# A change to a kernel

A Trainium2 kernel in Tile for eight cores. Each change is traced through the code before it is run; then its result is given, and at the end why.

## The reference

~~~python
import numpy as np
import jax
import jax.numpy as jnp
def _softmax(x, axis=-1):
    return jax.nn.softmax(x, axis=axis)
def _gelu(x):
    return jax.nn.gelu(x, approximate=True)
def _silu(x):
    return jax.nn.silu(x)
def _sigmoid(x):
    return jax.nn.sigmoid(x)
def _layernorm(x, axis=-1, eps=1e-05):
    m = jnp.mean(x, axis=axis, keepdims=True)
    v = jnp.var(x, axis=axis, keepdims=True)
    return (x - m) / jnp.sqrt(v + eps)
def _scatter_add(tgt, idx, src, axis=0):
    return tgt.at[idx].add(src)
def _segment_sum(src, seg, n):
    return jax.ops.segment_sum(src, seg, n)
kernel_name = 'mk_seq_preln_d1_jaxref_r4_17151c'
def setup_float32(seed: int=0):
    np.random.seed(seed)
    _w = jnp.asarray
    def _L0_attn_setup():
        import jax, jax.numpy as jnp
        import numpy as np
        DIM_MODEL = 512
        DQK = 64
        DV = 64
        NUM_HEADS = 32
        NUM_GROUPS = 8
        H_PER_G = NUM_HEADS // NUM_GROUPS
        ROPE_THETA = 10000.0
        RMS_EPS = 1e-06
        def _rope(x):
            d = x.shape[-1]
            s = x.shape[-2]
            inv_freq = 1.0 / ROPE_THETA ** (jnp.arange(0, d, 2, dtype=jnp.float32) / d)
            ang = jnp.arange(s, dtype=jnp.float32)[:, None] * inv_freq[None, :]
            cos, sin = (jnp.cos(ang), jnp.sin(ang))
            x1, x2 = (x[..., :d // 2], x[..., d // 2:])
            return jnp.concatenate([x1 * cos - x2 * sin, x2 * cos + x1 * sin], axis=-1)
        key = jax.random.key(0)
        k1, k2, k3 = jax.random.split(key, 3)
        b, s = (2, 512)
        concat = NUM_HEADS * DQK + NUM_GROUPS * (DQK + DV)
        x = jax.random.normal(k1, (b, s, DIM_MODEL), dtype=jnp.float32)
        w_in = jax.random.normal(k2, (concat, DIM_MODEL), dtype=jnp.float32) * DIM_MODEL ** (-0.5)
        w_out = jax.random.normal(k3, (DIM_MODEL, NUM_HEADS * DV), dtype=jnp.float32) * (NUM_HEADS * DV) ** (-0.5)
        rms_w = jnp.ones((DIM_MODEL,), dtype=jnp.float32)
        return {'x': x, 'w_in': w_in, 'w_out': w_out, 'rms_w': rms_w}
    _L0_attn_in = _L0_attn_setup()
    def _L0_ffn_setup():
        import jax, jax.numpy as jnp
        import numpy as np
        D_MODEL = 512
        D_EXPERT = 2048
        EPS = 1e-08
        def ternary_quant(w):
            scale = jnp.mean(jnp.abs(w)) + EPS
            q = jnp.clip(jnp.round(w / scale), -1.0, 1.0) * scale
            return w + jax.lax.stop_gradient(q - w)
        key = jax.random.key(0)
        k_x, k_up, k_gate, k_down = jax.random.split(key, 4)
        std_in = 1.0 / np.sqrt(D_MODEL)
        std_exp = 1.0 / np.sqrt(D_EXPERT)
        return {'x': jax.random.normal(k_x, (4, 512, D_MODEL), dtype=jnp.float32), 'W_up': jax.random.normal(k_up, (D_EXPERT, D_MODEL), dtype=jnp.float32) * std_in, 'W_gate': jax.random.normal(k_gate, (D_EXPERT, D_MODEL), dtype=jnp.float32) * std_in, 'W_down': jax.random.normal(k_down, (D_MODEL, D_EXPERT), dtype=jnp.float32) * std_exp}
    _L0_ffn_in = _L0_ffn_setup()
    _d = {'L0_attn_x': _L0_attn_in['x'], 'L0_attn_w_in': _L0_attn_in['w_in'], 'L0_attn_w_out': _L0_attn_in['w_out'], 'L0_attn_rms_w': _L0_attn_in['rms_w'], 'L0_ffn_W_up': _L0_ffn_in['W_up'], 'L0_ffn_W_gate': _L0_ffn_in['W_gate'], 'L0_ffn_W_down': _L0_ffn_in['W_down']}
    _x0 = _d['L0_attn_x']
    _d['L0_attn_x'] = jax.random.normal(jax.random.fold_in(jax.random.key(0), 1), (1, 2048, 512), dtype=_x0.dtype)
    del _x0
    return _d
def reference_float32(L0_attn_x, L0_attn_w_in, L0_attn_w_out, L0_attn_rms_w, L0_ffn_W_up, L0_ffn_W_gate, L0_ffn_W_down):
    def _L0_attn_ref(x, w_in, w_out, rms_w):
        import jax, jax.numpy as jnp
        import numpy as np
        DIM_MODEL = 512
        DQK = 64
        DV = 64
        NUM_HEADS = 32
        NUM_GROUPS = 8
        H_PER_G = NUM_HEADS // NUM_GROUPS
        ROPE_THETA = 10000.0
        RMS_EPS = 1e-06
        def _rope(x):
            d = x.shape[-1]
            s = x.shape[-2]
            inv_freq = 1.0 / ROPE_THETA ** (jnp.arange(0, d, 2, dtype=jnp.float32) / d)
            ang = jnp.arange(s, dtype=jnp.float32)[:, None] * inv_freq[None, :]
            cos, sin = (jnp.cos(ang), jnp.sin(ang))
            x1, x2 = (x[..., :d // 2], x[..., d // 2:])
            return jnp.concatenate([x1 * cos - x2 * sin, x2 * cos + x1 * sin], axis=-1)
        b, s, _ = x.shape
        y = x * jax.lax.rsqrt(jnp.mean(x * x, axis=-1, keepdims=True) + RMS_EPS) * rms_w
        y = jnp.einsum('bsm,cm->bsc', y, w_in)
        cq = NUM_HEADS * DQK
        ck = NUM_GROUPS * DQK
        q, k, v = (y[..., :cq], y[..., cq:cq + ck], y[..., cq + ck:])
        q = q.reshape(b, s, NUM_GROUPS, H_PER_G, DQK).transpose(0, 2, 3, 1, 4)
        k = k.reshape(b, s, NUM_GROUPS, DQK).transpose(0, 2, 1, 3)[:, :, None]
        v = v.reshape(b, s, NUM_GROUPS, DV).transpose(0, 2, 1, 3)[:, :, None]
        q = _rope(q)
        k = _rope(k)
        qk = jnp.einsum('bghsd,bgxpd->bghsp', q, k) * DQK ** (-0.5)
        causal = jnp.tril(jnp.ones((s, s), dtype=bool))
        qk = jnp.where(causal, qk, -jnp.inf)
        attn = jax.nn.softmax(qk, axis=-1)
        o = jnp.einsum('bghsp,bgxpd->bghsd', attn, v)
        o = o.transpose(0, 3, 1, 2, 4).reshape(b, s, NUM_HEADS * DV)
        y = jnp.einsum('bsc,mc->bsm', o, w_out)
        return x + y
    def _L0_ffn_ref(x, W_up, W_gate, W_down):
        import jax, jax.numpy as jnp
        import numpy as np
        D_MODEL = 512
        D_EXPERT = 2048
        EPS = 1e-08
        def ternary_quant(w):
            scale = jnp.mean(jnp.abs(w)) + EPS
            q = jnp.clip(jnp.round(w / scale), -1.0, 1.0) * scale
            return w + jax.lax.stop_gradient(q - w)
        wu = ternary_quant(W_up)
        wg = ternary_quant(W_gate)
        wd = ternary_quant(W_down)
        up = jnp.einsum('bsd,ed->bse', x, wu)
        gate = jnp.einsum('bsd,ed->bse', x, wg)
        hidden = jax.nn.silu(up) * gate
        return jnp.einsum('bse,de->bsd', hidden, wd)
    x = L0_attn_x
    x = x + _L0_attn_ref(_layernorm(x, axis=-1), L0_attn_w_in, L0_attn_w_out, L0_attn_rms_w)
    x = x + _L0_ffn_ref(_layernorm(x, axis=-1), L0_ffn_W_up, L0_ffn_W_gate, L0_ffn_W_down)
    return x
_drawn_inputs = setup_float32
def setup_float32(seed=0):
    import zlib
    import numpy as np
    out = dict(_drawn_inputs(seed))
    spreads = {'L0_attn_rms_w': (1.0, 0.6)}
    factors = {}
    for name, (base, spread) in spreads.items():
        noise = np.random.default_rng([zlib.crc32(name.encode()), seed]).standard_normal(out[name].shape)
        drawn = base * np.exp(spread * noise) if base else spread * noise
        out[name] = jnp.asarray(drawn.astype(out[name].dtype))
    for name, factor in factors.items():
        out[name] = (out[name] * factor).astype(out[name].dtype)
    return out
def setup_inputs():
    return {k: jnp.asarray(v).astype(jnp.bfloat16) for k, v in setup_float32(0).items()}
def reference(**inputs):
    out = reference_float32(**{k: v.astype(jnp.float32) for k, v in inputs.items()})
    return jax.tree.map(lambda v: v.astype(jnp.bfloat16), out)
~~~

## The kernel

This version passes the check below.

~~~python
import numpy as np
from concourse import mybir
import concourse.bass as bass
from concourse.kernels.custom_comms.mesh import tile_mesh_allgather_device, tile_mesh_alltoall_device
F = mybir.ActivationFunctionType
A = mybir.AluOpType
BF = mybir.dt.bfloat16
F32 = mybir.dt.float32
I32 = mybir.dt.int32
X = mybir.AxisListType.X
G = [list(range(8))]
CORES = ("core_a", "core_b", "hbm")
def input_shard_spec():
    return {
        "L0_attn_w_out": (None, CORES),
        "L0_ffn_W_up": (CORES, None),
        "L0_ffn_W_gate": (CORES, None),
        "L0_ffn_W_down": (None, CORES),
    }
def _tables():
    p = np.arange(128) % 64
    b0, b1, i = p // 32, (p // 16) % 2, p % 16
    f = b0 * 16 + i
    inv = 1.0 / 10000.0 ** (2.0 * f / 64.0)
    ang = np.arange(2048, dtype=np.float64)[None, :] * inv[:, None]
    cos = np.cos(ang)
    sin = np.sin(ang) * np.where(b1 == 0, -1.0, 1.0)[:, None]
    rope = np.stack([cos, sin], axis=1).astype(np.float32)
    d = b1 * 32 + b0 * 16 + i
    perm = np.zeros((64, 64), np.float32)
    perm[d[:64], p[:64]] = 1.0
    eye = np.eye(128, dtype=np.float32)
    pq = np.zeros((128, 128), np.float32)
    pq[:64, :64] = perm
    pq[64:, 64:] = perm
    pk = np.eye(128, dtype=np.float32)
    pk[:64, :64] = perm
    k = np.arange(128)[:, None]
    q = np.arange(128)[None, :]
    tri = (q >= k).astype(np.float32)
    misc = np.concatenate([eye, pq, pk, tri], axis=1)
    return rope, misc
def kernel(tc, ins, outs):
    nc = tc.nc
    x = ins["L0_attn_x"][0]
    w_in, w_out, rms = ins["L0_attn_w_in"], ins["L0_attn_w_out"], ins["L0_attn_rms_w"]
    W_up, W_gate, W_down = ins["L0_ffn_W_up"], ins["L0_ffn_W_gate"], ins["L0_ffn_W_down"]
    out = outs[0][0]
    rope_np, misc_np = _tables()
    import ml_dtypes
    rope_d = nc.inline_tensor(rope_np.astype(ml_dtypes.bfloat16), name="rope_tab")
    misc_d = nc.inline_tensor(misc_np.astype(ml_dtypes.bfloat16), name="misc_tab")
    sb = tc.sbuf_pool(name="sb", bufs=1)
    wk = tc.sbuf_pool(name="wk", bufs=2)
    with sb as sb, wk as wk, tc.psum_pool(name="pS", bufs=2) as pS, tc.psum_pool(
        name="pO", bufs=2
    ) as pO, tc.psum_pool(name="pM", bufs=2) as pM:
        woT = sb.tile([128, 8, 2, 512], BF, name="woT")
        x0, y0 = woT[:, 0:4, 0, :], woT[:, 0:4, 1, :]
        ones = sb.tile([128, 128], F32, name="ones")
        nc.vector.memset(ones[:], 1.0)
        warm = sb.tile([128, 1], F32, name="warm")
        nc.scalar.activation(warm[:], ones[:, 0:1], F.Exp)
        for h in range(2):
            eng = nc.scalar if h else nc.sync
            eng.dma_start(
                out=x0[:, 2 * h : 2 * h + 2, :],
                in_=x[256 * h : 256 * h + 256, :].rearrange("(a p) d -> p a d", p=128),
            )
        misc = sb.tile([128, 4, 128], BF, name="misc")
        nc.scalar.dma_start(out=misc[:], in_=misc_d[:, :].rearrange("p (a b) -> p a b", a=4))
        ident, permq, permk, tri = (misc[:, i, :] for i in range(4))
        pid = nc.sync.partition_id()
        xt = sb.tile([128, 2, 512], BF, name="xt")
        wi = sb.tile([128, 3, 512], BF, name="wi")
        rw = sb.tile([128, 4], BF, name="rw")
        nc.sync.dma_start(out=wi[0:64, 2, :], in_=w_in[bass.ds(pid * 64 + 2048, 64), :])
        nc.sync.dma_start(out=wi[64:128, 2, :], in_=w_in[bass.ds(pid * 64 + 2560, 64), :])
        with nc.allow_non_contiguous_dma(reason="512 values"):
            nc.scalar.dma_start(out=rw[:], in_=rms[:].rearrange("(k p) -> p k", p=128))
        nc.sync.dma_start(
            out=wi[:, 0:2, :],
            in_=w_in[bass.ds(pid * 256, 256), :].rearrange("(a p) d -> p a d", p=128),
        )
        for h in range(2):
            nc.sync.dma_start(
                out=xt[64 * h : 64 * h + 64, :, :],
                in_=x.rearrange("(i q) d -> q i d", i=2)[bass.ds(pid * 64 + 512 * h, 64), :, :],
            )
        rope = sb.tile([128, 4, 2, 512], BF, name="rope")
        wu = sb.tile([128, 2, 512], BF, name="wu")
        wg = sb.tile([128, 2, 512], BF, name="wg")
        wd = sb.tile([128, 4, 256], BF, name="wd")
        wo = sb.tile([128, 4, 256], BF, name="wo")
        k2 = sb.tile([128, 8, 128], BF, name="k2")
        vaug = sb.tile([128, 16, 65], BF, name="vaug")
        nc.gpsimd.memset(vaug[:], 1.0)
        st = sb.tile([128, 6, 6], F32, name="st")
        mv = sb.tile([128, 6, 2], F32, name="mv")
        vv = sb.tile([128, 8], F32, name="vv")
        rs = sb.tile([128, 8], F32, name="rs")
        nb = sb.tile([128, 2], F32, name="nb")
        rwf = sb.tile([128, 4], F32, name="rwf")
        xres = sb.tile([128, 2, 512], F32, name="xres")
        xresh = [sb.tile([128, 256], F32, name=f"xresh{i}") for i in range(2)]
        yTo = sb.tile([128, 4, 64, 4], BF, name="yTo")
        yTs = [sb.tile([128, 2, 512, 4], BF, name=f"yT{i}") for i in range(2)]
        def yT(c):
            return yTs[c // 2][:, c % 2, :, :]
        def rsqrt(dst, v, n, p=128, eng=nc.vector):
            h = wk.tile([p, n], I32, tag="rq_h")
            nc.vector.tensor_scalar(h[:], v.bitcast(I32), 1, None, A.arith_shift_right)
            g = wk.tile([p, n], I32, tag="rq_g")
            eng.tensor_scalar(g[:], h[:], -1.0, 1597463007.0, A.mult, A.add)
            cur = g[:].bitcast(F32)
            for it in range(2):
                t = wk.tile([p, n], F32, tag="rq_t")
                if n == 1 and eng is nc.vector:
                    if it == 0:
                        half = wk.tile([p, 1], F32, tag="rq_v")
                        eng.tensor_scalar(half[:], v, -0.5, None, A.mult)
                    eng.scalar_tensor_tensor(t[:], cur, half[:], cur, A.mult, A.mult)
                    nt = wk.tile([p, n], F32, tag="rq_n")
                    o = dst if it == 1 else nt[:]
                    eng.scalar_tensor_tensor(o, t[:], 1.5, cur, A.add, A.mult)
                    cur = o
                    continue
                eng.tensor_tensor(t[:], cur, cur, op=A.mult)
                if eng is nc.vector:
                    eng.scalar_tensor_tensor(t[:], t[:], -0.5, v, A.mult, A.mult)
                else:
                    eng.tensor_tensor(t[:], t[:], v, op=A.mult)
                    eng.tensor_scalar(t[:], t[:], -0.5, 1.5, A.mult, A.add)
                nt = wk.tile([p, n], F32, tag="rq_n")
                o = dst if it == 1 else nt[:]
                if eng is nc.vector:
                    eng.scalar_tensor_tensor(o, t[:], 1.5, cur, A.add, A.mult)
                else:
                    eng.tensor_tensor(o, t[:], cur, op=A.mult)
                cur = o
        def ln_factors(a, b, v, eng):
            for i in range(a, b):
                nc.vector.bn_aggr(mv[:, i, :], st[:, i, :])
            eng.tensor_scalar(vv[:, a:b], mv[:, a:b, 1], 1.0 + 1e-6, 1e-11, A.mult, A.add)
            if v > b:
                eng.tensor_scalar(vv[:, b:v], mv[:, a:b, 1], 1e-5, None, A.add)
            rsqrt(rs[:, a:v], vv[:, a:v], v - a, eng=eng)
        def ln_first():
            for i in range(4):
                nc.vector.bn_stats(st[:, i, :], x0[:, i, :])
            ln_factors(0, 4, 4, nc.vector)
            for i in range(4):
                nc.vector.tensor_scalar(
                    y0[:, i, :], x0[:, i, :], mv[:, i, 0:1], rs[:, i : i + 1], A.subtract, A.mult
                )
            for j in range(2):
                nc.vector.bn_stats(st[:, 4 + j, :], xt[:, j, :])
            ln_factors(4, 6, 8, nc.gpsimd)
            nc.gpsimd.tensor_tensor(nb[:], mv[:, 4:6, 0], rs[:, 4:6], op=A.mult)
            nc.gpsimd.tensor_scalar(nb[:], nb[:], -1.0, None, A.mult)
            for i in range(4):
                pool, tag = (pM, "mm") if i < 2 else (pO, "O")
                pt = pool.tile([128, 4, 128], BF, tag=tag)
                for k in range(4):
                    nc.tensor.transpose(pt[:, k, :], y0[:, i, 128 * k : 128 * k + 128], ident)
                dst = yT(0)[:, 128 * i : 128 * i + 128, :].rearrange("p t k -> p k t")
                nc.scalar.activation(dst, pt[:], F.Copy)
        def warm_up(n, pool=pO, tag="O"):
            junk = pool.tile([128, 512], F32, tag=tag)
            for i in range(n):
                nc.tensor.matmul(
                    junk[:], lhsT=ident, rhs=misc[:].rearrange("p a b -> p (a b)"), start=True, stop=True
                )
        gathered = []
        def ln_own(i):
            y = wk.tile([128, 512], BF, tag="y2")
            nc.scalar.activation(
                y[:], xt[:, i, :], F.Identity, bias=nb[:, i : i + 1], scale=rs[:, 4 + i : 5 + i]
            )
            pt = pM.tile([128, 4, 128], BF, tag="mm")
            for k in range(4):
                nc.tensor.transpose(pt[:, k, :], y[:, 128 * k : 128 * k + 128], ident)
            for c in ((1,) if i == 0 else (2, 3)):
                h = 64 * (c % 2)
                gathered.append(
                    nc.scalar.activation(yTo[:, c, :, :].rearrange("p t k -> p k t"), pt[:, :, h : h + 64], F.Copy)
                )
                tile_mesh_allgather_device(
                    tc,
                    yT(c).rearrange("p (r t) k -> p r t k", r=8),
                    yTo[:, c, :, :],
                    "R p t k -> S p R t k",
                    replica_groups=G,
                    stream="y",
                )
        wqT = sb.tile([128, 4, 256], BF, name="wqT")
        wkvT = sb.tile([128, 4, 3, 64], BF, name="wkvT")
        wvT = wkvT[:, :, 2, :]
        def prep_in():
            nc.scalar.activation(rwf[:], rw[:], F.Copy)
            pk = pS.tile([128, 4, 128], BF, tag="S")
            for k in range(4):
                nc.tensor.transpose(pk[:, k, :], wi[:, 2, 128 * k : 128 * k + 128], permk)
            pq = pS.tile([128, 4, 256], BF, tag="S")
            for k in range(4):
                for a in range(2):
                    nc.tensor.transpose(
                        pq[:, k, 128 * a : 128 * a + 128], wi[:, a, 128 * k : 128 * k + 128], permq
                    )
            for k in range(4):
                nc.scalar.activation(
                    wkvT[:, k, 0:3:2, :],
                    pk[:, k, :].rearrange("p (a b) -> p a b", a=2),
                    F.Copy,
                    scale=rwf[:, k : k + 1],
                )
            nc.scalar.activation(wkvT[:, :, 1, :], wkvT[:, :, 0, :], F.Copy)
            for k in range(4):
                nc.scalar.activation(wqT[:, k, :], pq[:, k, :], F.Copy, scale=rwf[:, k : k + 1])
        def load(t, w):
            nc.sync.dma_start(out=t[:], in_=w[:, :].rearrange("(a p) d -> p a d", p=128))
        nc.sync.dma_start(out=rope[:, 0, :, :], in_=rope_d[:, :, 0:512])
        load(wu, W_up)
        load(wg, W_gate)
        load(wd, W_down)
        for c in range(1, 4):
            nc.sync.dma_start(out=rope[:, c, :, :], in_=rope_d[:, :, 512 * c : 512 * c + 512])
        load(wo, w_out)
        pend = []
        def flush():
            for e in list(pend):
                e.pop(0)()
                if not e:
                    pend.remove(e)
        def drain():
            while pend:
                flush()
        qT = sb.tile([128, 2, 2048], BF, name="qT")
        qS = sb.tile([128, 2, 2048], BF, name="qS")
        swap = [i ^ 16 for i in range(32)]
        def proj(c, m):
            cs = slice(512 * c, 512 * c + 512)
            ps = pM.tile([128, 512], F32, tag="mm")
            for k in range(4):
                w = wkvT[:, k, 0:2, :].rearrange("p a b -> p (a b)") if m == 2 else wqT[:, k, 128 * m : 128 * m + 128]
                nc.tensor.matmul(ps[:], lhsT=w, rhs=yT(c)[:, :, k], start=(k == 0), stop=(k == 3))
            def post():
                raw = wk.tile([128, 512], BF, tag="raw")
                nc.scalar.activation(raw[:], ps[:], F.Copy)
                t1 = wk.tile([128, 512], BF, tag="t1")
                t2 = wk.tile([128, 512], BF, tag="t2")
                on_dve = c == 0 and m == 0
                def rot():
                    sw = wk.tile([128, 512], BF, tag="sw")
                    nc.vector.stream_shuffle(sw[:].bitcast(F32), raw[:].bitcast(F32), swap)
                    nc.vector.tensor_tensor(t1[:], raw[:], rope[:, c, 0, :], op=A.mult)
                    nc.vector.tensor_tensor(t2[:], sw[:], rope[:, c, 1, :], op=A.mult)
                def join():
                    if m == 2:
                        for par in range(2):
                            r = slice(64 * par, 64 * par + 64)
                            v1 = t1[r, :].rearrange("p (a b n) -> p a b n", a=2, b=2)[:, :, par, :]
                            v2 = t2[r, :].rearrange("p (a b n) -> p a b n", a=2, b=2)[:, :, par, :]
                            nc.vector.tensor_tensor(k2[r, 2 * c : 2 * c + 2, :], v1, v2, op=A.add)
                    else:
                        nc.vector.tensor_tensor(qT[:, m, cs], t1[:], t2[:], op=A.add)
                        eng = nc.vector if on_dve else nc.gpsimd
                        eng.tensor_copy(qS[64:128, m, cs], qT[0:64, m, cs])
                        eng.tensor_copy(qS[0:64, m, cs], qT[64:128, m, cs])
                pend.append([rot, join])
            pend.append([post])
            yield 1.05
        def kv(c):
            yield from proj(c, 2)
            yield from vproj(c)
        def vproj(c):
            pv = pM.tile([128, 4, 64], F32, tag="mm")
            for t in range(4):
                for k in range(4):
                    nc.tensor.matmul(
                        pv[:, t, :],
                        lhsT=yT(c)[:, 128 * t : 128 * t + 128, k],
                        rhs=wvT[:, k, :],
                        start=(t == 0 and k == 0),
                        stop=(k == 3),
                        skip_group_check=True,
                    )
            pend.append([lambda: nc.vector.tensor_copy(vaug[:, 4 * c : 4 * c + 4, 0:64], pv[:])])
            yield 0.55
        den = sb.tile([128, 4, 4, 4], F32, name="den")
        NT = (128, 64, 64)
        oT = [[sb.tile([128, 8, n], BF, name=f"oT{i}{p}") for p in range(2)] for i, n in enumerate(NT)]
        oR = [[sb.tile([128, 8, n], BF, name=f"oR{i}{p}") for p in range(2)] for i, n in enumerate(NT)]
        units, groups = [], []
        for c in range(4):
            for hd in range(4):
                u = dict(c=c, hd=hd)
                gs = [[(4 * c, 0, 0), (4 * c + 1, 1, 0), (4 * c + 3, 3, 384)], [(4 * c + 2, 2, 0)]]
                gs += [[(j, 0, 0), (j + 1, 0, 0)] for j in range(0, 4 * c, 2)]
                for i, g in enumerate(gs):
                    groups.append(dict(u=u, g=g, gi=i, first=i == 0, last=i == len(gs) - 1))
                units.append(u)
        osbs = {}
        def row_max(u, ntri, eyef):
            c, hd = u["c"], u["hd"]
            m, hi = hd // 2, hd % 2
            qq = (qS, qT) if hi else (qT, qS)
            nm = wk.tile([128, 4], F32, tag="nm")
            for i in range(4):
                qb = 4 * c + i
                parts = []
                for par in range(2):
                    r = slice(64 * par, 64 * par + 64)
                    pairs = (qb - par) // 2 + 1
                    parts += [(par, r, a, min(a + 4, pairs)) for a in range(0, pairs, 4)]
                pm = wk.tile([128, 4], F32, tag="pm")
                for s_, (par, r, a, b) in enumerate(parts):
                    ps = pM.tile([128, 4, 128], F32, tag="mm")
                    diag = qb % 2 == par and b == qb // 2 + 1
                    nc.tensor.matmul(
                        ps[:, 0 : b - a, :],
                        lhsT=qq[par][r, m, 128 * qb : 128 * qb + 128],
                        rhs=k2[r, a:b, :],
                        start=True,
                        stop=not diag,
                        skip_group_check=True,
                    )
                    if diag:
                        nc.tensor.matmul(
                            ps[:, b - a - 1, :], lhsT=ntri, rhs=ident, start=False, stop=True, skip_group_check=True
                        )
                    nc.vector.tensor_reduce(
                        pm[:, s_ : s_ + 1], ps[:, 0 : b - a, :].rearrange("p a b -> p (a b)"), axis=X, op=A.max
                    )
                nc.vector.tensor_reduce(nm[:, i : i + 1], pm[:, 0 : len(parts)], axis=X, op=A.max)
            nc.vector.tensor_scalar(nm[:], nm[:], -1.0, None, A.mult)
            pt = pM.tile([4, 128], F32, tag="mm")
            nc.tensor.transpose(pt[:], nm[:], eyef)
            nmT = wk.tile([4, 128], F32, tag="nmT")
            nc.vector.tensor_copy(nmT[:], pt[:])
            return nmT
        def scores(G_, exact=None):
            u, c = G_["u"], G_["u"]["c"]
            m, hi = u["hd"] // 2, u["hd"] % 2
            qq = (qS, qT) if hi else (qT, qS)
            S = pS.tile([128, 2, 512], F32, tag="S")
            for j, q0, col in G_["g"]:
                par = j % 2
                r = slice(64 * par, 64 * par + 64)
                nc.tensor.matmul(
                    S[:, par, col : col + 512 - 128 * q0],
                    lhsT=k2[r, j // 2, :],
                    rhs=qq[par][r, m, 512 * c + 128 * q0 : 512 * c + 512],
                    start=(col == 0),
                    stop=exact is None,
                    skip_group_check=True,
                )
                if exact is None:
                    continue
                nmT, ntri, eyef = exact
                for q_ in range(q0, 4):
                    cc = col + 128 * (q_ - q0)
                    o = S[:, par, cc : cc + 128]
                    if j == 4 * c + q_:
                        nc.tensor.matmul(o, lhsT=ident, rhs=ntri, start=False, stop=False, skip_group_check=True)
                    nc.tensor.matmul(
                        o,
                        lhsT=eyef[0:4, q_ : q_ + 1].to_broadcast([4, 128]),
                        rhs=nmT[:],
                        start=False,
                        stop=True,
                        skip_group_check=True,
                    )
            P = wk.tile([128, 2, 512], BF, tag="P", bufs=5)
            G_["P"] = P
            if G_["gi"] == 1:
                nc.scalar.activation(P[:, 0, 0:256], S[:, 0, 0:256], F.Exp, scale=0.125)
            else:
                nc.scalar.activation(P[:], S[:], F.Exp, scale=0.125)
        def masks(G_):
            P = G_["P"]
            if G_["gi"] == 1:
                nc.vector.tensor_tensor(P[:, 0, 0:128], P[:, 0, 0:128], tri, op=A.mult)
            elif G_["gi"] == 0:
                nc.vector.tensor_tensor(
                    P[:, :, 0:128], P[:, :, 0:128], tri.unsqueeze(1).to_broadcast([128, 2, 128]), op=A.mult
                )
                nc.vector.tensor_tensor(P[:, 1, 384:512], P[:, 1, 384:512], tri, op=A.mult)
        def values(G_):
            u, P = G_["u"], G_["P"]
            c, hd = u["c"], u["hd"]
            if G_["first"]:
                O = pO.tile([128, 4, 65], F32, tag="O")
                u["O"] = O
            O = u["O"]
            for j, q0, col in G_["g"]:
                for q_ in range(q0, 4):
                    cc = col + 128 * (q_ - q0)
                    nc.tensor.matmul(
                        O[:, q_, :],
                        lhsT=P[:, j % 2, cc : cc + 128],
                        rhs=vaug[:, j, :],
                        start=(G_["first"] and j == 4 * c and q_ == 0),
                        stop=(G_["last"] and j == G_["g"][-1][0]),
                        skip_group_check=True,
                    )
            if not G_["last"]:
                return
            if hd == 0:
                osb = wk.tile([128, 4, 256], BF, tag="osb")
                osbs[c] = osb
            osb = osbs[c]
            nc.vector.tensor_copy(den[:, c, hd, :], O[:, :, 64])
            rc = wk.tile([128, 4], F32, tag="rc")
            nc.vector.reciprocal(rc[:], den[:, c, hd, :])
            nc.vector.tensor_tensor(
                osb[:, :, 64 * hd : 64 * hd + 64],
                O[:, :, 0:64],
                rc[:].unsqueeze(2).to_broadcast([128, 4, 64]),
                op=A.mult,
            )
        def pair_out(c, p):
            osb = osbs[c]
            T = max(0, c - 1)
            pt = pM.tile([128, 4, 128], BF, tag="mm")
            for i in range(4):
                nc.tensor.transpose(pt[:, i, :], osb[:, i, 128 * p : 128 * p + 128], ident)
            def post():
                h = 64 if c == 1 else 0
                nc.vector.tensor_copy(
                    oT[T][p][:, :, h : h + 64].rearrange("p (a b) t -> p a b t", b=2),
                    pt[:].rearrange("p a (b t) -> p a b t", b=2),
                )
                if c > 0:
                    tile_mesh_alltoall_device(tc, oR[T][p][:], oT[T][p][:], replica_groups=G, stream="a")
            pend.append([post])
            yield 0.3
        ab = sb.tile([128, 3], F32, name="ab")
        abR = sb.tile([128, 8, 3], F32, name="abR")
        ab1 = sb.tile([128, 3], F32, name="ab1")
        thr = sb.tile([128, 2, 3], F32, name="thr")
        sc = sb.tile([128, 3], F32, name="sc")
        scl = sb.tile([128, 2], F32, name="scl")
        wuT = sb.tile([128, 8, 4, 256], BF, name="wuT")
        wgT = sb.tile([128, 8, 4, 256], BF, name="wgT")
        wdT = sb.tile([128, 8, 2, 512], BF, name="wdT")
        def scales(i):
            w = (wu, wg, wd)[i]
            ja = wk.tile([128, 1024], BF, tag="tg", bufs=1)
            nc.scalar.activation(ja[:], w[:].rearrange("p a b -> p (a b)"), F.Abs, accum_out=ab[:, i : i + 1])
            if i == 2:
                tile_mesh_allgather_device(
                    tc, abR[:], ab[:], "R p k -> S p R k", replica_groups=G, stream="w"
                )
        def scales2():
            drain()
            nc.vector.tensor_reduce(ab1[:], abR[:].rearrange("p r k -> p k r"), axis=X, op=A.add)
        def scales3():
            drain()
            ps = pM.tile([128, 3], F32, tag="mm")
            nc.tensor.matmul(ps[:], lhsT=ones[:], rhs=ab1[:], start=True, stop=True)
            nc.vector.tensor_scalar(sc[:], ps[:], 1.0 / (2048 * 512), 1e-8, A.mult, A.add)
            nc.vector.tensor_scalar(thr[:, 0, :], sc[:], 0.5, None, A.mult)
            nc.vector.tensor_scalar(thr[:, 1, :], sc[:], -0.5, None, A.mult)
            nc.vector.tensor_scalar(scl[:, 0:1], sc[:, 0:1], -0.5, None, A.mult)
            nc.vector.tensor_tensor(scl[:, 1:2], sc[:, 1:2], sc[:, 2:3], op=A.mult)
            nc.vector.tensor_tensor(scl[:, 1:2], scl[:, 1:2], scl[:, 0:1], op=A.mult)
        def prep_wo():
            woTo = wk.tile([128, 2, 512], BF, tag="wTo")
            for a in range(2):
                pt = pM.tile([128, 4, 128], BF, tag="mm")
                for m in range(4):
                    nc.tensor.transpose(pt[:, m, :], wo[:, m, 128 * a : 128 * a + 128], ident)
                def post(a=a, pt=pt):
                    nc.vector.tensor_copy(woTo[:, a, :], pt[:].rearrange("p a b -> p (a b)"))
                    if a == 1:
                        tile_mesh_allgather_device(
                            tc, woT[:], woTo[:], "R p a m -> S p R a m", replica_groups=G, stream="w"
                        )
                pend.append([post])
                yield 0.3
        tq = []
        def ternary(i):
            w = (wu, wg, wd)[i]
            g = wk.tile([128, 1024], BF, tag="tg", bufs=1)
            wf = w[:].rearrange("p a b -> p (a b)")
            tq.append(wf)
            return [
                lambda: nc.vector.tensor_scalar(g[:], wf, thr[:, 0, i : i + 1], None, A.is_gt),
                lambda: nc.vector.tensor_scalar(wf, wf, thr[:, 1, i : i + 1], None, A.is_lt),
                lambda: nc.gpsimd.tensor_tensor(wf, wf, g[:], op=A.subtract),
            ]
        def prep_ffn():
            for i, allw in enumerate((wuT, wgT, wdT)):
                pend.append(ternary(i))
                yield -8
                drain()
                dst = wk.tile([128, 1024], BF, tag="wTo")
                for a in range(2):
                    pt = pM.tile([128, 4, 128], BF, tag="mm")
                    for k in range(4):
                        s_ = 512 * a + 128 * k if i < 2 else 256 * k + 128 * a
                        nc.tensor.transpose(pt[:, k, :], tq[i][:, s_ : s_ + 128], ident)
                    def post(a=a, pt=pt, dst=dst, i=i, allw=allw):
                        if i < 2:
                            d = dst[:].rearrange("p (k e) -> p k e", k=4)
                            nc.vector.tensor_copy(d[:, :, 128 * a : 128 * a + 128], pt[:])
                        else:
                            d = dst[:].rearrange("p (a m) -> p a m", a=2)
                            nc.vector.tensor_copy(d[:, a, :], pt[:].rearrange("p a b -> p (a b)"))
                        if a == 1:
                            pat = "R p k e -> S p R k e"
                            tile_mesh_allgather_device(tc, allw[:], d, pat, replica_groups=G, stream="w")
                    pend.append([post])
                    yield 0.3
        gat = [
            yTs[0][:].rearrange("p a t k -> p (a t k)").rearrange("p (r d) -> p r d", r=8),
            yTs[1][:, 0].rearrange("p t k -> p (t k)").rearrange("p (r d) -> p r d", r=8),
            yTs[1][:, 1].rearrange("p t k -> p (t k)").rearrange("p (r d) -> p r d", r=8),
        ]
        WD = (512, 256, 256)
        x1s = [sb.tile([128, w], F32, name=f"x1_{i}") for i, w in enumerate(WD)]
        y2Ts = [sb.tile([128, 4, n], BF, name=f"y2T{i}") for i, n in enumerate(NT)]
        xress = [xres[:, 0, :], xresh[0][:], xresh[1][:]]
        def residual():
            def part(i):
                nc.vector.tensor_scalar(
                    xres[:, i, :], xt[:, i, :], mv[:, 4 + i, 0:1], rs[:, 6 + i : 7 + i], A.subtract, A.mult
                )
                nc.gpsimd.tensor_tensor(xres[:, i, :], xres[:, i, :], xt[:, i, :], op=A.add)
            def split():
                for i in range(2):
                    for h in range(2):
                        nc.gpsimd.tensor_copy(
                            xresh[i][64 * h : 64 * h + 64, :],
                            xres[64 * i : 64 * i + 64, 1, 256 * h : 256 * h + 256],
                        )
            pend.append([lambda: part(0), lambda: part(1), split])
        def halves(T, dst, lhsT, rhs, i, last):
            n, w = NT[T], WD[T]
            for h in range(128 // n):
                nc.tensor.matmul(
                    dst[n * h : n * h + n, :],
                    lhsT=lhsT,
                    rhs=rhs[:, w * h : w * h + w],
                    start=(i == 0),
                    stop=last,
                    skip_group_check=True,
                )
        def outproj(T, pool=pM, tag="mm"):
            n, w = NT[T], WD[T]
            x1 = x1s[T][:]
            po = pool.tile([128, w], F32, tag=tag)
            for i in range(16):
                halves(T, po, oR[T][i // 8][:, i % 8, :], woT[:, i % 8, i // 8, :], i, i == 15)
                if i == 3 or i == 7 or i == 11:
                    yield w / 487.0
            st2 = wk.tile([128, 2, 6], F32, tag="st2")
            mv2 = wk.tile([128, 2], F32, tag="mv2")
            ve = wk.tile([128, 1], F32, tag="ve")
            r2 = wk.tile([128, 1], F32, tag="r2")
            y2 = wk.tile([128, 512], BF, tag="y2")
            def p1():
                nc.vector.tensor_tensor(x1, po[:], xress[T], op=A.add)
            def p2():
                nc.vector.bn_stats(st2[:, 0, :], x1)
                if T == 0:
                    nc.vector.bn_aggr(mv2[:], st2[:, 0, :])
                else:
                    nc.vector.tensor_copy(st2[0:64, 1, :], st2[64:128, 0, :])
                    nc.vector.tensor_copy(st2[64:128, 1, :], st2[0:64, 0, :])
                    nc.vector.bn_aggr(mv2[:], st2[:])
                nc.vector.tensor_scalar(ve[:], mv2[:, 1:2], 1e-5, None, A.add)
            def p3():
                rsqrt(r2[:], ve[:], 1, eng=nc.vector if T == 2 else nc.gpsimd)
            def p4():
                nc.vector.tensor_scalar(y2[:, 0:w], x1, mv2[:, 0:1], r2[:], A.subtract, A.mult)
            pend.append([p1, p2, p3, lambda: None, p4])
            yield -8
            drain()
            pt = pM.tile([128, w], BF, tag="mm")
            for k in range(w // 128):
                nc.tensor.transpose(pt[:, 128 * k : 128 * k + 128], y2[:, 128 * k : 128 * k + 128], ident)
            if T == 0:
                dst, src = y2Ts[T][:], pt[:].rearrange("p (k t) -> p k t", k=4)
            else:
                dst = y2Ts[T][:].rearrange("p (h k) t -> p h k t", h=2)
                src = pt[:].rearrange("p (k h t) -> p h k t", k=2, h=2)
            pend.append([lambda: nc.vector.tensor_copy(dst, src)])
            yield 0.3
        hTs = {}
        def upgate(T, split):
            n = NT[T]
            hT = wk.tile([128, 16, n], BF, tag=f"hT{n}", bufs=1)
            hTs[T] = hT
            drain()
            per = 256 // n
            for g in range(16 // per):
                if split:
                    pair = pS.tile([128, 2, 512], F32, tag="S")
                    pu, pg = pair[:, 0, 0:256], pair[:, 1, 0:256]
                else:
                    bank = pM.tile([128, 2, 256], F32, tag="mm")
                    pu, pg = bank[:, 0, :], bank[:, 1, :]
                for dst, w in ((pu, wuT), (pg, wgT)):
                    for e in range(per):
                        et = per * g + e
                        for k in range(4):
                            nc.tensor.matmul(
                                dst[:, n * e : n * e + n],
                                lhsT=w[:, et // 2, k, 128 * (et % 2) : 128 * (et % 2) + 128],
                                rhs=y2Ts[T][:, k, :],
                                start=(e == 0 and k == 0 and (split or dst is pu)),
                                stop=(k == 3),
                                skip_group_check=True,
                            )
                th = wk.tile([128, 256], F32, tag="th")
                def p1(th=th, pu=pu):
                    nc.scalar.activation(th[:], pu, F.Tanh, scale=scl[:, 0:1])
                def p2(th=th, pu=pu, pg=pg, g=g):
                    uu = wk.tile([128, 256], BF, tag="uu")
                    nc.vector.scalar_tensor_tensor(uu[:], th[:], 1.0, pu, A.add, A.mult)
                    nc.vector.tensor_tensor(
                        hT[:, per * g : per * g + per, :].rearrange("p a b -> p (a b)"), uu[:], pg, op=A.mult
                    )
                pend.append([p1, p2])
                yield 1.05
        def down(T):
            n, w, hT = NT[T], WD[T], hTs[T]
            drain()
            pd = pM.tile([128, w], F32, tag="mm")
            for e in range(16):
                halves(T, pd, hT[:, e, :], wdT[:, e // 2, e % 2, :], e, e == 15)
                if e == 3 or e == 7 or e == 11:
                    yield w / 487.0
            def post():
                x2 = wk.tile([128, 512], BF, tag="x2")
                nc.vector.scalar_tensor_tensor(x2[:, 0:w], pd[:], scl[:, 1:2], x1s[T][:], A.mult, A.add)
                for ps_ in (slice(0, 128),) if T < 2 else (slice(0, 64), slice(64, 128)):
                    tile_mesh_allgather_device(
                        tc, gat[T][ps_], x2[ps_, 0:w], "R p d -> S p R d", replica_groups=G, stream=f"o{ps_.start}"
                    )
                for h in range(2):
                    c, d = (h, 0) if T == 0 else (T + 1, h)
                    nc.sync.dma_start(
                        out=out[512 * c : 512 * c + 512, w * d : w * d + w].rearrange("(r t) d -> t r d", r=8),
                        in_=gat[T][64 * h : 64 * h + 64],
                    )
            pend.append([post])
            yield w / 487.0
        def q(c):
            yield from proj(c, 0)
            yield from proj(c, 1)
        def run(*gens):
            for g in gens:
                for _ in g:
                    while len(pend) > 1:
                        flush()
        def spend(gen, cost):
            for v in gen:
                while len(pend) > 1:
                    flush()
                cost -= max(v, 0.0)
                if cost <= 0:
                    break
        fill = [
            [0, 4, kv(1)],
            [0, 6, q(1)],
            [2, 99, prep_wo()],
            [8, 19, kv(2)],
            [8, 21, q(2)],
            [16, 99, prep_ffn()],
            [24, 43, kv(3)],
            [24, 45, q(3)],
            [30, 99, outproj(0)],
            [36, 99, upgate(0, False)],
            [36, 99, down(0)],
            [54, 99, outproj(1)],
            [56, 99, upgate(1, False)],
            [56, 99, down(1)],
        ]
        n = len(groups)
        def step(i, forced):
            for t in fill:
                if t[0] <= i and (not forced or t[1] <= i):
                    while len(pend) > 1:
                        flush()
                    cost = next(t[2], None)
                    if cost is None:
                        fill.remove(t)
                        return 0.0
                    if cost < 0:
                        for o in fill[fill.index(t) :]:
                            if o is t or o[1] == 99:
                                o[0] = max(o[0], i - cost)
                        return 0.0
                    return cost
            return None
        def rate(i):
            return 0.6 if i < 24 else 1.0 if i < 54 else 0.7
        def fillers(i, credit):
            while credit > 0.5:
                cost = step(i, False)
                if cost is None:
                    return min(credit, 1.0)
                credit -= cost
            return credit
        with tc.manual_schedule(
            engines={mybir.EngineType.PE, mybir.EngineType.Activation, mybir.EngineType.DVE}
        ):
            warm_up(4)
            prep_in()
            warm_up(3)
            ln_first()
            warm_up(6, pS, "S")
            scales(0)
            run(proj(0, 2), proj(0, 0), vproj(0))
            ln_own(0)
            ln_own(1)
            drain()
            scales(1)
            scores(groups[0])
            scores(groups[1])
            masks(groups[0])
            run(proj(0, 1))
            drain()
            scales(2)
            credit = 0.0
            for i in range(0, n, 2):
                if i == 10:
                    scales2()
                if i == 14:
                    scales3()
                if i == 26:
                    residual()
                while step(i, True) is not None:
                    pass
                flush()
                for j in (i + 2, i + 3):
                    if j < n:
                        if groups[j]["first"] and groups[j]["u"]["hd"] == 0:
                            drain()
                        scores(groups[j])
                flush()
                if i > 0:
                    masks(groups[i])
                masks(groups[i + 1])
                credit = fillers(i, credit + 2 * rate(i))
                for j in (i, i + 1):
                    G_ = groups[j]
                    values(G_)
                    if G_["last"] and G_["u"]["hd"] % 2:
                        task = pair_out(G_["u"]["c"], G_["u"]["hd"] // 2)
                        fill.insert(0, [i + 2 if i + 2 < n else i, i + 4, task])
            last = outproj(2, pS, "S")
            rest = (v for t in fill[1:] for v in t[2])
            run(fill[0][2])
            drain()
            next(last)
            next(last)
            spend(rest, 2.0)
            drain()
            for v in last:
                if v < 0:
                    break
            flush()
            spend(rest, 3.0)
            drain()
            run(last)
            run(rest)
            run(upgate(2, True), down(2))
            drain()
        safe = wk.tile([128, 64], F32, tag="safe", bufs=1)
        cnt = wk.tile([128, 1], F32, tag="cnt", bufs=1)
        cntR = wk.tile([128, 8, 1], F32, tag="cntR", bufs=1)
        cnt1 = wk.tile([128, 1], F32, tag="cnt1", bufs=1)
        flag = wk.tile([128, 1], I32, tag="flag", bufs=1)
        dflat = den[:].rearrange("p a b c -> p (a b c)")
        nc.vector.tensor_scalar(safe[:], dflat, 1e26, None, A.is_lt)
        nc.vector.scalar_tensor_tensor(safe[:], dflat, 1e-22, safe[:], A.is_gt, A.mult)
        nc.vector.tensor_reduce(cnt[:], safe[:], axis=X, op=A.add)
        tile_mesh_allgather_device(tc, cntR[:], cnt[:], "R p k -> S p R k", replica_groups=G, stream="f")
        nc.vector.tensor_reduce(cnt1[:], cntR[:].rearrange("p r k -> p (r k)"), axis=X, op=A.add)
        pf = pM.tile([128, 1], F32, tag="mm")
        nc.tensor.matmul(pf[:], lhsT=ones[:], rhs=cnt1[:], start=True, stop=True)
        nc.vector.tensor_scalar(flag[:], pf[:], 65535.5, None, A.is_lt)
        unsafe = nc.values_load(flag[0:1, 0:1], min_val=0, max_val=1)
        with tc.If(unsafe > 0):
            ntri_t = wk.tile([128, 128], BF, tag="ntri", bufs=1)
            nc.vector.tensor_scalar(ntri_t[:], tri, -1.0, 1e30, A.add, A.mult)
            eyef = wk.tile([128, 128], F32, tag="eyef", bufs=1)
            nc.vector.tensor_copy(eyef[:], ident)
            for G_ in groups:
                u = G_["u"]
                if G_["first"]:
                    u["max"] = row_max(u, ntri_t[:], eyef[:])
                scores(G_, (u["max"], ntri_t[:], eyef[:]))
                values(G_)
                if G_["last"] and u["hd"] % 2:
                    run(pair_out(u["c"], u["hd"] // 2))
                    drain()
            for T in range(3):
                run(outproj(T), upgate(T, True), down(T))
                drain()
~~~

## The check

Each version is built for the chip and then run in the instruction-level simulator with its race detector on. The run must end, and the outputs must be finite and agree with the reference within bounds. A version can fail by a data race, a semaphore race, a deadlock, NaN or inf, wrong values, a read of memory that it has not written, or a refusal by the build. The simulator fills memory that was never written with NaN and refuses most reads of bytes that still belong to an earlier tile. Tile gives a tile its slot at its first write; tiles of one tag take their slots in the order in which the code first writes them, while other ready work may be reordered; a deadlock over slots is found when the kernel is built.

## Change 1, to the kernel above

~~~diff
--- before.py
+++ after.py
@@ -153,18 +153,21 @@
                 nc.vector.tensor_scalar(
                     y0[:, i, :], x0[:, i, :], mv[:, i, 0:1], rs[:, i : i + 1], A.subtract, A.mult
                 )
-            for j in range(2):
-                nc.vector.bn_stats(st[:, 4 + j, :], xt[:, j, :])
-            ln_factors(4, 6, 8, nc.gpsimd)
-            nc.gpsimd.tensor_tensor(nb[:], mv[:, 4:6, 0], rs[:, 4:6], op=A.mult)
-            nc.gpsimd.tensor_scalar(nb[:], nb[:], -1.0, None, A.mult)
             for i in range(4):
                 pool, tag = (pM, "mm") if i < 2 else (pO, "O")
                 pt = pool.tile([128, 4, 128], BF, tag=tag)
                 for k in range(4):
                     nc.tensor.transpose(pt[:, k, :], y0[:, i, 128 * k : 128 * k + 128], ident)
                 dst = yT(0)[:, 128 * i : 128 * i + 128, :].rearrange("p t k -> p k t")
-                nc.scalar.activation(dst, pt[:], F.Copy)
+                if i % 2:
+                    nc.scalar.activation(dst, pt[:], F.Copy)
+                else:
+                    nc.vector.tensor_copy(dst, pt[:])
+            for j in range(2):
+                nc.vector.bn_stats(st[:, 4 + j, :], xt[:, j, :])
+            ln_factors(4, 6, 8, nc.gpsimd)
+            nc.gpsimd.tensor_tensor(nb[:], mv[:, 4:6, 0], rs[:, 4:6], op=A.mult)
+            nc.gpsimd.tensor_scalar(nb[:], nb[:], -1.0, None, A.mult)
         def warm_up(n, pool=pO, tag="O"):
             junk = pool.tile([128, 512], F32, tag=tag)
             for i in range(n):
@@ -215,8 +218,11 @@
                     scale=rwf[:, k : k + 1],
                 )
             nc.scalar.activation(wkvT[:, :, 1, :], wkvT[:, :, 0, :], F.Copy)
-            for k in range(4):
-                nc.scalar.activation(wqT[:, k, :], pq[:, k, :], F.Copy, scale=rwf[:, k : k + 1])
+            def evac_q(ks):
+                for k in ks:
+                    nc.scalar.activation(wqT[:, k, :], pq[:, k, :], F.Copy, scale=rwf[:, k : k + 1])
+            evac_q((0, 1))
+            return lambda: evac_q((2, 3))
         def load(t, w):
             nc.sync.dma_start(out=t[:], in_=w[:, :].rearrange("(a p) d -> p a d", p=128))
         nc.sync.dma_start(out=rope[:, 0, :, :], in_=rope_d[:, :, 0:512])
@@ -709,21 +715,21 @@
             engines={mybir.EngineType.PE, mybir.EngineType.Activation, mybir.EngineType.DVE}
         ):
             warm_up(4)
-            prep_in()
+            rest_q = prep_in()
             warm_up(3)
             ln_first()
-            warm_up(6, pS, "S")
+            rest_q()
+            warm_up(4, pM, "mm")
             scales(0)
             run(proj(0, 2), proj(0, 0), vproj(0))
             ln_own(0)
-            ln_own(1)
-            drain()
-            scales(1)
+            drain()
             scores(groups[0])
             scores(groups[1])
-            masks(groups[0])
+            ln_own(1)
             run(proj(0, 1))
             drain()
+            scales(1)
             scales(2)
             credit = 0.0
             for i in range(0, n, 2):
~~~

### Trace

1. Hunks in order.
 - Hunk 1a, `ln_first`: the `bn_stats(st[:, 4 + j, :], ...)` block, `ln_factors(4, 6, 8, nc.gpsimd)` and the two `nb` instructions move below the y0 transposes. It touches st, mv, vv, rs, nb.
 - Hunk 1b: of the four evacuations of `pt` into yT(0), those with i = 0 and 2 go to `nc.vector.tensor_copy`; i = 1 and 3 stay on ScalarE. It touches tags mm and O.
 - Hunk 2, `prep_in`: wqT for k = 0, 1 is written at once, and k = 2, 3 by a returned closure. It touches `pq` (tag S) and wqT.
 - Hunk 3a: `rest_q()` runs after `ln_first()`; `warm_up(6, pS, "S")` becomes `warm_up(4, pM, "mm")`.
 - Hunk 3b: `ln_own(1)` moves behind `drain()` and two `scores` calls, `scales(1)` moves down, and the line `masks(groups[0])` is removed.

2. Hunk 1a: does any reader of mv[4:6], rs[4:8] or nb run before the writes? The first is `ln_own(0)`, with `bias=nb[:, i : i + 1]` and `scale=rs[:, 4 + i : 5 + i]`, called after `ln_first()` has returned. `residual` comes at i == 26. The GpSimd work reads vv, mv and rs, all SBUF. Program text still writes before reading, and Tile derives the waits from those accesses, so the move closes.

3. Hunk 1b: operands. `pt` is bf16 in PSUM, `dst` is bf16 in SBUF with a rearranged view of [128, 4, 128]. VectorE may read PSUM at any dtype, and the narrow-write hazard concerns outputs in PSUM only. Do two engines write the same yT(0) bytes? Token ranges are 128*i to 128*i+127: VectorE has 0-127 and 256-383, ScalarE has 128-255 and 384-511. They are disjoint. The banks differ too: i = 0 and 1 use the two mm slots, i = 2 and 3 the two O slots, so readers on different engines are in different banks.

4. Hunk 2: is wqT complete before use? `proj(0, 0)` takes `wqT[:, k, 128 * m : 128 * m + 128]` for k = 0..3. `rest_q()` writes k = 2, 3 before `run(proj(0, 2), proj(0, 0), vproj(0))` in the text. The closure captures `pq` and `rwf`, both live. Could another S tile take the bank of `pq` first? Tag S has two slots: pk in one, pq in the other. With the S warm-up gone, the next S tile is that of `scores(groups[0])`, after `rest_q()`, and the following one is that of `scores(groups[1])`. Those inherit the slots of pk and pq, whose last reads (wkvT, wqT) are earlier on ScalarE.

5. Can the fixed engine order form a cycle over slots? Tag mm is first written by ln i = 0, ln i = 1, junk, proj(0,2), proj(0,0), pv, ln_own(0), ln_own(1), proj(0,1). Junk needs the VectorE copy of i = 0 or the ScalarE copy of i = 1, whichever frees its slot first; each needs only TensorE transposes already issued. proj(0,2) needs both copies. proj(0,0) needs junk's matmuls. In `run`, after proj(0,0) pend holds two posts, so they flush: raw copies, rots, joins. pv then takes the slot of proj(0,2), and ln_own(0) that of proj(0,0). The new `drain()` emits the vaug copy from pv before `ln_own(1)` needs a slot. No wait points forward on an engine's own queue.

6. Tag O: two warm-ups, then ln i = 2 and i = 3, then O tiles in `values`. The junk tiles are released by their own matmuls; the ln tiles by one VectorE and one ScalarE copy. This closes without a cycle.

7. The early scores: groups[0] is c = 0, hd = 0, gi = 0, with g = (0,0,0), (1,1,0), (3,3,384); groups[1] is (2,2,0). They read k2 pairs 0 and 1, qT and qS at m = 0, all joined inside the run. S is filled: half 0 by 512 columns, half 1 by 384 plus 128. No unwritten byte is read by the full `F.Exp`.

8. `ln_own(1)` after the scores: its y2 slot and `pt` are free as in step 5. Allgathers on stream "y" keep the order c = 1, 2, 3, and the first reader of yT(1) is the fill `kv(1)`, taken in the loop. `scales(1)` precedes `scales(2)`, whose gather reads all of `ab`; tag tg has one slot with uses in code order.

9. The removed `masks(groups[0])`: does another line mask that group? The loop has `if i > 0:` / `masks(groups[i])`, then `masks(groups[i + 1])`. At i = 0 the first is skipped and only groups[1] is masked. At i = 2, groups[2] and groups[3]; at the last trip both again. `scores` with exact None does nothing after the exponential. So no line on the main path multiplies groups[0]'s P by `tri`.

10. Effect: for c = 0, hd = 0, `masks` with gi == 0 would have zeroed future keys in P[:, 0, 0:128] (j = 0, query block 0), P[:, 1, 0:128] (j = 1, block 1) and P[:, 1, 384:512] (j = 3, block 3). `values(groups[0])` now multiplies these unmasked with `vaug[:, j, :]`, whose 65th column of ones also swells the denominator. Query 0 averages 128 keys where the reference uses one. Every core does it, since hd is local: 8 of 32 heads, over 384 of the 2048 tokens.

11. Does the fallback repair it? `unsafe` is set only if some `den` lies outside 1e-22 to 1e26. Extra positive exponentials of ordinary size leave the sums within that, so the `tc.If` body does not run. Nor does a NaN arise: the scores of masked pairs are finite.

12. Is the error large? For early tokens a quarter of the heads carry a wrong mixture; at query 0 those heads return a 128-key mixture in place of v of key 0. With v of order one, the projected error is a sizeable fraction of the attention term, far above bf16 rounding, and it enters x1 and the FFN. The exact bound is not printed.

13. Weighing: ordering, slots, operands and initialisation all close. The one certain fault, on every schedule, is the missing causal mask for groups[0], which gives finite but wrong numbers. The forecast is that the run ends and the comparison fails on values.

Verdict before the run: it gives wrong values (chance of passing: 3 in 100).

### Result

The version gave wrong values.

~~~text
AssertionError: relative error 3.749604e-02 > 2e-2
assert 0.037496042084676426 < 0.02
~~~

## Trying a fix

Steps 9 and 10 found this fault: the relative error 3.749604e-02 against the bound 2e-2 is what the unmasked P of groups[0] leaves, since change 1 removed `masks(groups[0])` and the loop skips it at i == 0. A repair has to supply that one call after `scores(groups[0])` and before `values`.

~~~diff
--- before.py
+++ after.py
@@ -727,4 +727,5 @@
             scores(groups[0])
             scores(groups[1])
+            masks(groups[0])
             ln_own(1)
             run(proj(0, 1))
~~~

The call stands after both early `scores` and ahead of `values(groups[0])`, so all three diagonal blocks of groups[0] are multiplied by `tri` exactly once; `masks(groups[1])` stays in the loop. It adds three-block VectorE work that waits only on the exponential of groups[0], allocates no tile and takes no slot. The remaining risk is a second fault hidden by the first in the moved `ln_own(1)`, the split wqT copies or the changed slot order, which the failing run's completion makes unlikely. Chance of passing: 95 in 100.

The patched version passed the check.

The run passed, so it confirms that masking groups[0] once, ahead of `values`, cures the fault; the patched version was not run on a chip. Nothing of change 1 is given up but the removal of this line. Dropping `if i > 0:` would be another place. The forecast's "waits only on the exponential of groups[0]" is too narrow: the multiply also reads `tri` and keeps its place in VectorE's fixed order.

## Why change 1 failed

The reference sets future keys to -inf with `causal`, so on the main path each group that holds diagonal blocks has to be multiplied by `tri` between its exponential and its `values`; the fallback adds `ntri` to the scores instead. Before the change, the call ahead of the loop did this for the first group, and the guard `if i > 0:` kept it from being repeated.

A chip executing the failing program would omit the same causal mask, so it would be wrong there too (not run). The rule comes from the code and the reference.

The trace in hindsight. The forecast was right, and by the real cause. Step 9 decided it, and the patched version, which differs by that one call, passed. Step 10's counts hold on recount as a span: three diagonal blocks, one head per core, 8 of 32 heads, and blocks of 384 of 2048 tokens; the last query of each block loses nothing by the missing mask, so 381 tokens change.

Step 12 left the bound open, and the message supplied it. Step 11's claim that the fallback stays idle rested on scores of ordinary size, a judgement and not a printed line; a finite wrong result fits it. The failing message did not test the slot order of step 5, but that run ended with a comparison, so no deadlock came first; the patched version passed with the same order of tiles.

To carry over. When a prologue call is removed or moved in a software-pipelined loop, check each first-trip guard such as `if i > 0:` that relied on it, and list for group 0 which line still does that work.
